# A change to a kernel

A Trainium2 kernel in Tile. Each change is traced through the code before it is run; then its result is given, and at the end why.

## The inputs

From the reference program:

~~~python
kernel_name = 'mk_seq_preln_d2_jaxref_r8_b7c2e4'
~~~

The reference program's inputs, by name, type and shape:

~~~text
L0_attn_x: float32 [8, 1024, 128]
L0_attn_Wq: float32 [256, 128]
L0_attn_Wkv_down: float32 [64, 128]
L0_attn_Wk_up: float32 [256, 64]
L0_attn_Wv_up: float32 [256, 64]
L0_attn_Wo: float32 [128, 256]
L0_ffn_gate_w: float32 [14, 128]
L0_ffn_w1: float32 [14, 128, 256]
L0_ffn_b1: float32 [14, 256]
L0_ffn_w2: float32 [14, 256, 128]
L0_ffn_b2: float32 [14, 128]
L1_attn_Wq: float32 [128, 128]
L1_attn_Wk: float32 [128, 128]
L1_attn_Wv: float32 [128, 128]
L1_attn_Wo: float32 [128, 128]
L1_ffn_router_w: float32 [8, 128]
L1_ffn_W1: float32 [8, 128, 512]
L1_ffn_b1: float32 [8, 512]
L1_ffn_W2: float32 [8, 512, 128]
L1_ffn_b2: float32 [8, 128]
~~~

## The kernel

This version passes the check below. Parts that the changes do not touch are left out, as marked.

~~~python
from contextlib import ExitStack
from types import SimpleNamespace
import concourse.bass as bass
import concourse.tile as tile
from concourse import mybir
from concourse._compat import with_exitstack
F32 = mybir.dt.float32
BF16 = mybir.dt.bfloat16
U32 = mybir.dt.uint32
AF = mybir.ActivationFunctionType
ALU = mybir.AluOpType
AX = mybir.AxisListType
PSUM = bass.MemoryType.PSUM
P = 128
NB = 8
T = 1024
D = 128
CPB = T // P
NCHUNK = NB * CPB
# ... lines 20 to 25 left out
CAP0 = NB * T
TW0 = 256
TI0 = TW0 // P
NT0 = 2 * NB * T // TW0 + E0
# ... lines 30 to 37 left out
PAIR = 2
NPAIR = NCHUNK // PAIR
FEPS = 1e-6
E1, F1 = 8, 512
# ... lines 42 to 46 left out
CPK = BLK // P
NBLK = NB * T // BLK
NT1 = NB * T // TW0 + E1
ROWS1 = E1 * REG0 + TW0
# ... lines 51 to 66 left out
):
    nc = tc.nc
    keep = ctx.enter_context(tc.tile_pool(name="keep", bufs=1))
    stat = ctx.enter_context(tc.tile_pool(name="stat", bufs=2))
    xs = []
    for b in range(NB):
# ... lines 73 to 88 left out
    xT = [None] * NB
    mvs = [keep.tile([P, CPB, 2], F32, name=f"mv{b}", tag=f"mv{b}") for b in range(NB)]
    rstds = [keep.tile([P, CPB], F32, name=f"rs{b}", tag=f"rs{b}") for b in range(NB)]
    def probabilities(b, w_sb, ne, psum, ptag):
        lg = psum.tile([P, CPB, ne], F32, name="lg", tag=ptag)
# ... lines 94 to 97 left out
        shape = [P, CPB, ne]
        mx = stat.tile([P, CPB], F32, name="mx")
        nc.vector.tensor_reduce(mx, lg, AX.X, ALU.max)
        pr = stat.tile(shape, F32, name="pr", tag=f"pr{ne}")
        nc.vector.tensor_tensor(pr, lg, mx.unsqueeze(2).to_broadcast(shape), ALU.subtract)
        nc.scalar.activation(pr, pr, AF.Exp)
        sm = stat.tile([P, CPB], F32, name="sm")
        nc.vector.tensor_reduce(sm, pr, AX.X, ALU.add)
        nc.vector.reciprocal(sm, sm)
        nc.vector.tensor_tensor(pr, pr, sm.unsqueeze(2).to_broadcast(shape), ALU.mult)
        return pr
    def first_of_largest(pr, ne, indices, oh, fi):
        shape = [P, CPB, ne]
        pm = stat.tile([P, CPB], F32, name="pm")
        nc.vector.tensor_reduce(pm, pr, AX.X, ALU.max)
        cand = stat.tile(shape, F32, name="cand", tag=f"cand{ne}")
        nc.vector.tensor_tensor(cand, pr, pm.unsqueeze(2).to_broadcast(shape), ALU.is_equal)
        nc.vector.scalar_tensor_tensor(
            cand, cand, -NOT_AN_EXPERT, indices.unsqueeze(1).to_broadcast(shape), ALU.mult, ALU.add
        )
        nc.vector.tensor_reduce(fi, cand, AX.X, ALU.min)
        nc.vector.tensor_tensor(oh, cand, fi.unsqueeze(2).to_broadcast(shape), ALU.is_equal)
        return pm
    def expert_tables(tab, psum, ptag, counts, ne, nt):
        tot = psum.tile([P, ne], F32, name="tot", tag=ptag)
        nc.tensor.matmul(tot, lhsT=ones, rhs=counts, start=True, stop=True)
        per = CAP0 // TW0
        grid = tab.tile([P, ne, per], F32, name="grid")
        nc.vector.tensor_tensor(
            grid, tot.unsqueeze(2).to_broadcast([P, ne, per]),
            cst[:, C_TW:C_TW + per].unsqueeze(1).to_broadcast([P, ne, per]), ALU.is_gt,
        )
        tiles = tab.tile([P, ne], F32, name="tiles")
        nc.vector.tensor_reduce(tiles, grid, AX.X, ALU.add)
        upto = tab.tile([P, ne], F32, name="upto")
        nc.vector.tensor_tensor_scan(upto, ones[:, :ne], tiles, 0.0, ALU.mult, ALU.add)
        jshape = [1, nt, ne]
        past = tab.tile(jshape, F32, name="past")
        nc.vector.tensor_tensor(
# ... lines 137 to 147 stand in the diff
        nc.vector.memset(lead[:, ne:], float(ne * REG0))
# ... lines 149 to 161 stand in the diff
        def value(j):
            if j not in held:
                n = min(6, nt - j)
                _, values = nc.values_load_multi_w_load_instructions(
                    table[0:1, j:j + n], engines=[engine], min_val=0, max_val=top,
                    skip_runtime_bounds_check_because="the table is clamped where it is made",
                )
                held.update(zip(range(j, j + n), values))
            return held.pop(j)
        return value
    layer0 = ctx.enter_context(ExitStack())
    routes = layer0.enter_context(tc.tile_pool(name="routes", bufs=1))
    dram = ctx.enter_context(tc.tile_pool(name="dram", bufs=1, space=bass.MemoryType.DRAM))
    rows_in = dram.tile([ROWS0, D], F32, name="rows_in")
    rows_out = dram.tile([NT0 * TW0, D], F32, name="rows_out")
    chosen = routes.tile([P, 2, NB, CPB], F32, name="chosen")
    shares = routes.tile([P, 2, NB, CPB], F32, name="shares")
    ranks = routes.tile([P, 2, NB, CPB], F32, name="ranks")
    counts = routes.tile([P, E0], F32, name="counts")
    nc.gpsimd.memset(counts, 0.0)
    found = routes.tile([P, NB, 2, CPB], U32, name="found")
    layer0w = ctx.enter_context(ExitStack())
    blob = layer0w.enter_context(tc.tile_pool(name="blob", bufs=1)).tile([P, E0, B_END], F32, name="blob")
    with ExitStack() as ph:
        wts = ph.enter_context(tc.tile_pool(name="a_w", bufs=1))
        work = ph.enter_context(tc.tile_pool(name="a_work", bufs=2))
        stat0 = ph.enter_context(tc.tile_pool(name="a_stat", bufs=2))
        sc = ph.enter_context(tc.tile_pool(name="a_sc", bufs=3, space=PSUM))
        big = ph.enter_context(tc.tile_pool(name="a_big", bufs=3, space=PSUM))
        pvd = ph.enter_context(tc.tile_pool(name="a_pvd", bufs=1, space=PSUM))
        ph.enter_context(tc.manual_schedule(
            engines={mybir.EngineType.PE, mybir.EngineType.DVE, mybir.EngineType.Activation}
# ... lines 194 to 210 left out
        def load_rest():
            for b in range(1, NB):
# ... lines 213 to 216 left out
            pinned(
# ... lines 218 to 221 left out
                in_=nil.unsqueeze(1).to_broadcast([P, E0, TI0 * D]),
# ... lines 223 to 231 left out
        class Norm:
            def __init__(self, b, c0, n, xn, xt):
                self.b, self.c0, self.n, self.xn, self.xt = b, c0, n, xn, xt
                self.off = stat0.tile([P, n], F32, name=f"off{n}", bufs=3)
                self.st = stat0.tile([P, n, 6], F32, name=f"bnst{n}", bufs=2)
            def stats(self, i, n=2):
                for j in range(i, i + n):
                    nc.vector.bn_stats(self.st[:, j, :], xs[self.b][:, self.c0 + j, :])
                for j in range(i, i + n):
                    nc.vector.bn_aggr(mvs[self.b][:, self.c0 + j, :], self.st[:, j, :])
            def power(self):
                cs = slice(self.c0, self.c0 + self.n)
# ... lines 244 to 246 left out
            def offset(self):
                cs = slice(self.c0, self.c0 + self.n)
                nc.vector.scalar_tensor_tensor(
                    self.off, mvs[self.b][:, cs, 0], -1.0, rstds[self.b][:, cs], ALU.mult, ALU.mult
                )
            def scaled(self, i, shared=False):
                for j in (i, i + 1):
                    c = self.c0 + j
                    if shared and j % 2:
                        nc.vector.tensor_scalar(
                            self.xn[:, c, :], xs[self.b][:, c, :], mvs[self.b][:, c, 0:1],
                            rstds[self.b][:, c:c + 1], ALU.subtract, ALU.mult,
# ... lines 259 to 264 left out
            def turned(self, i, n=CPK):
                tp = bank((P, n, P), "tp")
                for j in range(n):
                    nc.tensor.transpose(tp[:, j, :], self.xn[:, self.c0 + i + j, :], ident)
                c = self.c0 + i
                nc.scalar.copy(self.xt[:, c * P:(c + n) * P], tp.rearrange("p c t -> p (c t)"))
# ... lines 271 to 297 left out
        def largest(n, qc, kb, hp, pools=(big, big)):
# ... lines 299 to 301 left out
            for h, pool in zip((2 * hp, 2 * hp + 1), pools):
# ... lines 303 to 308 left out
                nc.vector.tensor_reduce(nmps[n][:, h, qc, kb:kb + 1], ps, AX.X, ALU.max, negate=True)
        spreading = []
        def spread(n, qb):
            nm = stat0.tile([P, 4, CPK], F32, name="nm")
            spreading.append((n, qb, nm))
            nc.vector.tensor_reduce(nm, nmps[n][:, :, qb * CPK:(qb + 1) * CPK, :], AX.X, ALU.min)
# ... lines 315 to 343 left out
        def weigh(n, qb, kc, e, den, half=None):
# ... lines 345 to 349 left out
            for h in range(4):
                c0 = (4 * g + h) * HD0
                nc.tensor.matmul(
                    vds[key][32 * h:32 * h + 32, cols],
                    lhsT=ones[:, :HD0] if den else vs[b][:, kc, c0:c0 + HD0], rhs=e[:, h, cols],
                    start=kc == (1 if den else 0), stop=kc == CPB - 1 and half != 0,
                )
        def settle(n, qb, pieces):
# ... lines 358 to 363 left out
            w = BLK // pieces
            def divide(i):
                cols = slice(i * w, (i + 1) * w)
                nc.vector.reciprocal(s[:, cols], s[:, cols])
                pinned(
                    nc.gpsimd.tensor_tensor,
                    out_b[:, g, qb * BLK + i * w:qb * BLK + (i + 1) * w], top[:, cols], s[:, cols], ALU.mult,
                )
            return [lambda i=i: divide(i) for i in range(pieces)]
# ... lines 373 to 376 left out
        moving = []
# ... lines 378 to 380 left out
        class Finish:
            def __init__(self, b, c0, n):
                self.b, self.c0, self.n = b, c0, n
                self.shape = [P, n, E0]
                self.flat = "p c e -> p (c e)"
            def project(self, i, n=CPK):
                b, c0 = self.b, self.c0 + i
                ps = bank((P, n, D), "op")
                for j in range(n):
                    c = c0 + j
# ... lines 391 to 395 left out
                xv = xs[b][:, c0:c0 + n, :]
                nc.vector.tensor_tensor(xv, ps, xv, ALU.add)
            def norm(self):
# ... lines 399 to 403 left out
                return Norm(b, self.c0, self.n, self.xn, xT[b])
            def tile(self, name, shape=None, **kw):
                return stat0.tile([P, CPB, *(shape or self.shape)[2:]], F32, name=name, **kw)[:, :self.n]
            def logits(self):
                lg = bank(self.shape, "lg")
                for j in range(self.n):
                    c = self.c0 + j
                    nc.tensor.matmul(
                        lg[:, j, :], lhsT=xT[self.b][:, c * P:(c + 1) * P], rhs=gate_sb, start=True, stop=True
                    )
                mx = self.tile("mx", [P, self.n])
                nc.vector.tensor_reduce(mx, lg, AX.X, ALU.max)
                self.pr = self.tile("pr")
                nc.vector.tensor_tensor(
                    self.pr, lg, mx.unsqueeze(2).to_broadcast(self.shape), ALU.subtract
                )
            def exponentials(self):
                nc.scalar.activation(self.pr, self.pr, AF.Exp)
            def softmax(self):
                sm = self.tile("sm", [P, self.n])
                nc.vector.tensor_reduce(sm, self.pr, AX.X, ALU.add)
                nc.vector.reciprocal(sm, sm)
                nc.vector.tensor_tensor(
                    self.pr, self.pr, sm.unsqueeze(2).to_broadcast(self.shape), ALU.mult
                )
            def candidates(self, pr):
                pm = self.tile("pm", [P, self.n], bufs=4)
                nc.vector.tensor_reduce(pm, pr, AX.X, ALU.max)
                cand = self.tile("cand")
                nc.vector.tensor_tensor(cand, pr, pm.unsqueeze(2).to_broadcast(self.shape), ALU.is_equal)
                nc.vector.scalar_tensor_tensor(
                    cand, cand, -NOT_AN_EXPERT,
                    cst[:, C_I14:C_I14 + E0].unsqueeze(1).to_broadcast(self.shape), ALU.mult, ALU.add,
                )
                return pm, cand
            def choose(self, k, cand):
                fi = chosen[:, k, self.b, self.c0:self.c0 + self.n]
                nc.vector.tensor_reduce(fi, cand, AX.X, ALU.min)
                oh = self.tile(f"oh{k}_", bufs=2 - k)
                nc.vector.tensor_tensor(oh, cand, fi.unsqueeze(2).to_broadcast(self.shape), ALU.is_equal)
                return oh
            def first(self):
                self.p1, self.cand = self.candidates(self.pr)
            def second(self):
                self.oh1 = self.choose(0, self.cand)
                rest = self.tile("rest", bufs=1)
                nc.vector.scalar_tensor_tensor(rest, self.oh1, -2.0, self.pr, ALU.mult, ALU.add)
# ... lines 451 to 453 left out
            def fourth(self):
                self.oh2 = self.choose(1, self.cand)
            def weights(self):
# ... lines 457 to 460 left out
                for k, p in enumerate((self.p1, self.p2)):
                    nc.vector.tensor_tensor(shares[:, k, self.b, self.c0:self.c0 + self.n], p, s, ALU.mult)
            def count(self):
                n = self.n
                both, ahead = (
                    stat0.tile([P, E0, CPB + 1], F32, name=name, bufs=1) for name in ("both", "ahead")
                )
                if n < CPB:
                    nc.vector.memset(both, 0.0)
                nc.vector.tensor_copy(both[:, :, 0], counts)
                nc.vector.tensor_tensor(
                    both[:, :, 1:n + 1].rearrange("p e c -> p c e"), self.oh1, self.oh2, ALU.add
                )
                flat = "p e c -> p (e c)"
                nc.vector.tensor_tensor_scan(
                    ahead.rearrange(flat), restart.rearrange(flat), both.rearrange(flat), 0.0, ALU.mult, ALU.add
                )
                nc.vector.tensor_copy(counts, ahead[:, :, CPB])
                self.both, self.ahead = both[:, :, 1:n + 1], ahead[:, :, :n]
            def rank(self):
                ps = bank([P, E0, self.n], "rk")
                nc.tensor.matmul(
                    ps.rearrange("p e c -> p (e c)"), lhsT=below, rhs=self.both, start=True, stop=False
                )
                nc.tensor.matmul(
                    ps.rearrange("p e c -> p (e c)"), lhsT=ones, rhs=self.ahead, start=False, stop=True
                )
                self.picks = []
                for oh in (self.oh1, self.oh2):
                    pick = self.tile("cand")
                    nc.vector.tensor_tensor(pick, ps.rearrange("p e c -> p c e"), oh, ALU.mult)
                    self.picks.append(pick)
            def places(self):
                n, b, c0 = self.n, self.b, self.c0
                at = stat0.tile([P, 2, CPB], U32, name="at")
                for k in range(2):
                    mine = ranks[:, k, b, c0:c0 + n]
                    nc.vector.tensor_reduce(mine, self.picks[k], AX.X, ALU.add)
                    to = self.tile("to", [P, n])
                    nc.vector.scalar_tensor_tensor(
                        to, chosen[:, k, b, c0:c0 + n], float(REG0), mine, ALU.mult, ALU.add
                    )
                    nc.vector.tensor_scalar(at[:, k, :n], to, float(TW0), None, ALU.add)
                xn = self.xn
                def move(j, k):
                    ins = nc.gpsimd.indirect_dma_start(
                        out=rows_in, out_offset=bass.IndirectOffsetOnAxis(ap=at[:, k, j:j + 1], axis=0),
                        in_=xn[:, c0 + j, :], in_offset=None,
# ... lines 509 to 512 left out
                moving.extend(lambda j=j, k=k: move(j, k) for j in range(n) for k in range(2))
            def choice(self):
                return [
                    self.logits, self.exponentials, self.softmax, self.first, self.second, self.third,
                    self.fourth, self.count, self.rank, self.places, self.weights,
                ]
        blocks = [(n, qb) for n in range(2 * NB - 2) for qb in range(2)]
        blocks += [(2 * NB - 2, 0), (2 * NB - 1, 0), (2 * NB - 2, 1), (2 * NB - 1, 1)]
# ... lines 521 to 529 left out
        norms = [Norm(0, c0, CPK, xn, xT[0]) for c0 in (0, CPK)]
        for f in norms:
            f.stats(0, CPK)
            f.power()
        for f in norms:
            f.offset()
            for i in range(0, CPK, 2):
                f.scaled(i, shared=True)
            f.turned(0)
# ... lines 539 to 555 left out
        for h, piece in enumerate(beside):
            todo[h].append(piece)
        def at(h, f, *args):
            todo[h].append(lambda: f(*args))
        def normalised(h0, norm, stats, power, offset, scaled, turned):
# ... lines 561 to 611 left out
        for n, qb in blocks:
            for kc in range(CPB):
                for hp in range(2):
# ... lines 615 to 643 left out
                    if hp == 1:
                        weighing = (n, qb, kc, e)
                        if kc % 2 == 0:
                            first = e
# ... lines 648 to 681 left out
        for piece in f.choice():
            piece()
        for piece in moving:
# ... lines 685 to 696 left out
    counts1 = keep.tile([P, E1], F32, name="counts1")
# ... lines 698 to 729 left out
    with ExitStack() as ph:
        tab = ph.enter_context(tc.tile_pool(name="b_tab", bufs=1, reuse_waits="tile"))
        work = ph.enter_context(tc.tile_pool(name="b_work", bufs=2, reuse_waits="tile"))
        px = ph.enter_context(tc.tile_pool(name="b_px", bufs=2, space=PSUM, reuse_waits="tile"))
        ph_ps = ph.enter_context(tc.tile_pool(name="b_ph", bufs=4, space=PSUM, reuse_waits="tile"))
        py_ps = ph.enter_context(tc.tile_pool(name="b_py", bufs=2, space=PSUM, reuse_waits="tile"))
# ... lines 736 to 751 left out
            ps = px.tile([P, TI0, P], F32, name="px")
# ... lines 753 to 760 left out
                ps = ph_ps.tile([P, TW0], F32, name="ph")
# ... lines 762 to 767 left out
            ps = py_ps.tile([P, TI0, D], F32, name="py")
# ... lines 769 to 782 left out
        with tc.manual_schedule(
            engines={mybir.EngineType.PE, mybir.EngineType.DVE, mybir.EngineType.SP}
# ... lines 785 to 805 left out
        for b in range(NB):
            for k in range(2):
                pick = work.tile(shape, F32, name="pick")
                nc.vector.tensor_tensor(
                    pick, chosen[:, k, b, :].unsqueeze(2).to_broadcast(shape),
                    cst[:, C_J:C_J + E0].unsqueeze(1).to_broadcast(shape), ALU.is_equal,
                )
                nc.vector.tensor_tensor(pick, pick, tables0.base.unsqueeze(1).to_broadcast(shape), ALU.mult)
                to = work.tile([P, CPB], F32, name="to")
                nc.vector.tensor_reduce(to, pick, AX.X, ALU.add)
                nc.vector.tensor_tensor(found[:, b, k, :], ranks[:, k, b, :], to, ALU.subtract)
    layer0w.close()
    pv = keep.tile([P, E1, NCHUNK], F32, name="pv")
    late = ctx.enter_context(tc.tile_pool(name="late", bufs=1))
    blob_1 = late.tile([P, E1, L_END], F32, name="blob_1")
    where1 = late.tile([P, NCHUNK], U32, name="where1")
    with ExitStack() as ph:
        work = ph.enter_context(tc.tile_pool(name="c_work", bufs=2))
        pa = ph.enter_context(tc.tile_pool(name="c_pa", bufs=4, space=PSUM))
        stat1 = ph.enter_context(tc.tile_pool(name="c_stat", bufs=2))
        pk = ph.enter_context(tc.tile_pool(name="c_pk", bufs=1, space=PSUM))
        pm = ph.enter_context(tc.tile_pool(name="c_pm", bufs=3, space=PSUM))
        ph.enter_context(tc.manual_schedule(
            engines={mybir.EngineType.PE, mybir.EngineType.DVE, mybir.EngineType.Activation}
# ... lines 830 to 840 left out
        def stats(p):
            x1 = tokens_of(p)
            st = stat1.tile([P, PAIR, 6], F32, name="bnst1")
            mv = stat1.tile([P, PAIR, 2], F32, name="mv1", bufs=6)
            for i in range(PAIR):
                nc.vector.bn_stats(st[:, i, :], x1[:, i, :])
                nc.vector.bn_aggr(mv[:, i, :], st[:, i, :])
            ve = stat1.tile([P, PAIR], F32, name="ve1")
            nc.vector.tensor_scalar(ve, mv[:, :, 1], LN_EPS, None, ALU.add)
            rs = stat1.tile([P, PAIR], F32, name="rs1", bufs=6)
            tc.keep_in_program_order(nc.gpsimd.tensor_tensor(rs, ve, mhalf[:, :PAIR], ALU.pow))
            norms[p] = mv, rs
        def offset(p):
            mv, rs = norms[p]
            off = stat1.tile([P, PAIR], F32, name="off", bufs=4)
            nc.vector.scalar_tensor_tensor(off, mv[:, :, 0], -1.0, rs, ALU.mult, ALU.mult)
            norms[p] = off, rs
# ... lines 858 to 895 left out
        def combine(p, i):
            b, cs = at_pair(p)
            acc, c = accs[p], cs.start + i
            nc.vector.scalar_tensor_tensor(
                acc[:, i, :], gots[p][:, i, 1, :], shares[:, 1, b, c:c + 1], acc[:, i, :], ALU.mult, ALU.add
# ... lines 901 to 943 left out
        def advance(p, i, s):
# ... lines 945 to 955 left out
            nc.vector.tensor_tensor(state, sums[0], blockdiag, ALU.mult)
            n = 2 * i + s + 1
            states[p + n // 4, n % 4 // 2, n % 2] = state
        def scores1(p):
# ... lines 960 to 963 left out
            for g in range(2):
                nc.tensor.matmul(
                    ps[g].rearrange(flat), lhsT=low.rearrange("t s j -> t (s j)"),
                    rhs=later.unsqueeze(1).to_broadcast([SUB, PAIR * 4, SUB]), start=True, stop=True,
# ... lines 968 to 977 left out
            for g in range(4):
                if g >= 2:
                    nc.vector.tensor_tensor(
                        am[:, g].rearrange(flat), ps[g].rearrange(flat),
                        causal.unsqueeze(1).to_broadcast(shape), ALU.mult,
# ... lines 983 to 985 left out
        def within(p):
            oT = pm.tile([P, PAIR, 2, 2, SUB], F32, name="oT", tag="pm")
            am = ams.pop(p)
            for i in range(PAIR):
                for j in range(4):
                    hi, lo = divmod(j, 2)
                    for g in range(4):
                        last = nc.tensor.matmul(
                            oT[32 * g:32 * g + 32, i, hi, lo, :],
                            lhsT=vas[p % 4][:, H1 * i + 8 * lo + 4 * hi + g].rearrange("p s m -> p (s m)"),
                            rhs=am[:, g, i, j, :], start=True, stop=True,
                        )
            products[:] = [last.ins.name]
            oTs[p] = work.tile([P, PAIR, 2, 2 * SUB], F32, name="oTs")
            nc.scalar.copy(oTs[p], oT.rearrange("p c r l t -> p c r (l t)"))
        def turned(p):
# ... lines 1002 to 1017 left out
        def divide(p):
            o = os_.pop(p)
            z = work.tile([P, PAIR * H1], F32, name="z")
            nc.vector.tensor_scalar(z, o.rearrange("p c r g s m -> p (c r g s) m")[:, :, HD1], FEPS, None, ALU.add)
            nc.vector.reciprocal(z, z)
            atts[p] = att = work.tile([P, PAIR, 2, 8, HD1], F32, name="att")
            for i in range(PAIR):
                nc.vector.tensor_tensor(
                    att[:, i].rearrange("p s r m -> p r s m"),
                    o[:, i].rearrange("p r g s m -> p (r g) s m")[:, :, :, :HD1],
                    z[:, H1 * i:H1 * i + H1].rearrange("p (r s) -> p r s", s=2).unsqueeze(3).to_broadcast(
                        [P, 8, 2, HD1]
                    ),
                    ALU.mult,
                )
        def att_transposed(p):
            att = atts[p]
            tp = pm.tile([P, PAIR, P], F32, name="tp", tag="pm")
            for i in range(PAIR):
                nc.tensor.transpose(tp[:, i, :], att[:, i].rearrange("p s r m -> p (s r m)"), ident)
            atts[p] = work.tile([P, PAIR, 2, SUB], F32, name="attT")
            nc.scalar.copy(atts[p], tp.rearrange("p c (l t) -> p c l t", l=2))
        def project_out(p):
            attT = atts.pop(p)
            py = pm.tile([P, PAIR, D], F32, name="py", tag="pm")
            for i in range(PAIR):
                for lo in range(2):
                    for r, s in halves():
                        nc.tensor.matmul(
                            py[r, i, :], lhsT=attT[r, i, lo, :], rhs=wo_sb[r, lo, :],
                            start=lo == 0, stop=lo == 1,
                        )
            nc.vector.tensor_tensor(tokens_of(p), py, tokens_of(p), ALU.add)
        def back_norm(p):
            b, cs = at_pair(p)
            if p % PPB == 0:
                xT2s[b] = work.tile([P, T], F32, name="xT2", bufs=1)
            normalise(rows[b][:, cs, :D], p)
        def back_transposed(p):
            b, cs = at_pair(p)
            transposed(xT2s[b][:, cs.start * P:cs.stop * P], rows[b][:, cs, :D])
        moving = []
        class Route:
            def __init__(self, b, c0, n):
                self.b, self.c0, self.n = b, c0, n
                self.shape = [P, n, E1]
            def tile(self, name, shape=None):
                return stat1.tile([P, CPB, *(shape or self.shape)[2:]], F32, name=name, bufs=1)[:, :self.n]
            def logits(self):
                lg = pm.tile(self.shape, F32, name="lg", tag="pm")
                for j in range(self.n):
                    c = self.c0 + j
                    nc.tensor.matmul(
                        lg[:, j, :], lhsT=xT2s[self.b][:, c * P:(c + 1) * P], rhs=router_sb, start=True, stop=True
                    )
                mx = self.tile("mx1", [P, self.n])
                nc.vector.tensor_reduce(mx, lg, AX.X, ALU.max)
                self.pr = self.tile("pr1")
                nc.vector.tensor_tensor(
                    self.pr, lg, mx.unsqueeze(2).to_broadcast(self.shape), ALU.subtract
                )
            def exponentials(self):
                nc.scalar.activation(self.pr, self.pr, AF.Exp)
            def softmax(self):
                sm = self.tile("sm1", [P, self.n])
                nc.vector.tensor_reduce(sm, self.pr, AX.X, ALU.add)
                nc.vector.reciprocal(sm, sm)
                nc.vector.tensor_tensor(
                    self.pr, self.pr, sm.unsqueeze(2).to_broadcast(self.shape), ALU.mult
                )
            def first(self):
                self.top = self.tile("top", [P, self.n])
                nc.vector.tensor_reduce(self.top, self.pr, AX.X, ALU.max)
                self.cand = self.tile("cand1")
                nc.vector.tensor_tensor(
                    self.cand, self.pr, self.top.unsqueeze(2).to_broadcast(self.shape), ALU.is_equal
                )
                nc.vector.scalar_tensor_tensor(
                    self.cand, self.cand, -NOT_AN_EXPERT,
                    cst[:, C_I8:C_I8 + E1].unsqueeze(1).to_broadcast(self.shape), ALU.mult, ALU.add,
                )
            def choose(self):
                self.which = self.tile("which", [P, self.n])
                nc.vector.tensor_reduce(self.which, self.cand, AX.X, ALU.min)
                self.oh = self.tile("oh")
                nc.vector.tensor_tensor(
                    self.oh, self.cand, self.which.unsqueeze(2).to_broadcast(self.shape), ALU.is_equal
                )
            def count(self):
                n = self.n
                mine, ahead = (stat1.tile([P, E1, CPB + 1], F32, name=name, bufs=1) for name in ("mine", "ahead1"))
                if n < CPB:
                    nc.vector.memset(mine, 0.0)
                nc.vector.tensor_copy(mine[:, :, 0], counts1)
                nc.vector.tensor_copy(mine[:, :, 1:n + 1].rearrange("p e c -> p c e"), self.oh)
                flat = "p e c -> p (e c)"
                nc.vector.tensor_tensor_scan(
                    ahead.rearrange(flat), restart1.rearrange(flat), mine.rearrange(flat), 0.0, ALU.mult, ALU.add
                )
                nc.vector.tensor_copy(counts1, ahead[:, :, CPB])
                self.mine, self.ahead = mine[:, :, 1:n + 1], ahead[:, :, :n]
            def rank(self):
                ps = pm.tile([P, E1, self.n], F32, name="rk", tag="pm")
                flat = "p e c -> p (e c)"
                nc.tensor.matmul(ps.rearrange(flat), lhsT=below, rhs=self.mine, start=True, stop=False)
                nc.tensor.matmul(ps.rearrange(flat), lhsT=ones, rhs=self.ahead, start=False, stop=True)
                self.pick = self.tile("cand1")
                nc.vector.tensor_tensor(self.pick, ps.rearrange("p e c -> p c e"), self.oh, ALU.mult)
            def places(self):
                b, c0, n = self.b, self.c0, self.n
                to = self.tile("to1", [P, n])
                nc.vector.tensor_reduce(to, self.pick, AX.X, ALU.add)
                nc.vector.scalar_tensor_tensor(to, self.which, float(REG0), to, ALU.mult, ALU.add)
                cs = slice(b * CPB + c0, b * CPB + c0 + n)
                nc.vector.tensor_scalar(where1[:, cs], to, float(TW0), None, ALU.add)
                moving.extend(lambda c=c: move(rows[b], where1[:, b * CPB:(b + 1) * CPB], c) for c in range(c0, c0 + n))
            def keep_top(self):
                c0 = self.b * CPB + self.c0
                nc.vector.tensor_tensor(
                    pv[:, :, c0:c0 + self.n].rearrange("p e c -> p c e"), self.oh,
                    self.top.unsqueeze(2).to_broadcast(self.shape), ALU.mult,
                )
# ... lines 1140 to 1150 left out
            )
            tc.add_manual_dep(
                ins, last.name, mybir.DependencyInfo(mybir.DependencyClass.NoSync, mybir.DependencyReason.DATA),
                reason="the order of issue",
            )
        gathered = [0]
        def gather_to(n):
            for h in range(gathered[0], min(n, PAIR * NPAIR)):
                gather(*divmod(h, PAIR))
            gathered[0] = max(n, gathered[0])
        def stage(p, f, *args):
            if 0 <= p < NPAIR:
                f(p, *args)
        def scatter(n):
            for _ in range(n):
                if moving:
                    moving.pop(0)()
        def combined(p):
            weigh1(p)
            combine(p, 0)
            combine(p, 1)
            stats(p)
        slots = {}
        def planned(t, r, plan):
            pieces = (
                r.logits, r.exponentials, r.softmax, r.first, r.choose, r.count, r.rank, r.places, r.keep_top,
            )
            for f, (n, slot) in zip(pieces, plan):
                slots.setdefault((t + n, slot), []).append(f)
        for b in range(NB - 2):
            planned(PPB * b + PPB + 2, Route(b, 0, CPB), (
# ... lines 1182 to 1193 stand in the diff
        gather_to(4)
        combined(0)
        gather_to(6)
        offset(0)
        front_norm(0)
        front_transposed(0)
        combined(1)
        gather_to(8)
        front_project(0)
        combined(2)
        gather_to(9)
        offset(1)
        front_norm(1)
# ... lines 1207 to 1213 stand in the diff
            stage(t + 3, combine, 0)
            stage(t, scores1)
# ... lines 1216 to 1230 stand in the diff
            stage(t, advance, 0, 1)
            pieces(t, 1)
            stage(t - 1, turned)
            stage(t - 1, divide)
            stage(t + 3, offset)
# ... lines 1236 to 1241 stand in the diff
                for e in range(2 * t, 2 * t + 2):
                    store_nil(e)
            elif t < E1 // 2 + E1:
# ... lines 1245 to 1265 stand in the diff
                r = row_of1(j)
                t = work.tile([P, TI0, RW1], F32, name="xr", bufs=6)
                nc.sync.dma_start(
                    out=t.rearrange("p i d -> p (i d)"),
                    in_=rows1[bass.ds(r, TW0), :].rearrange("(p i) d -> p (i d)", i=TI0),
                )
                return t
            def stage1(j):
                e = expert_of1(j)
                t = work.tile([P, 1, L_END], F32, name="wt", bufs=3)
                nc.vector.tensor_copy(t, blob_1[:, bass.ds(e, 1), :])
                return t[:, 0, :]
            def turn1(t):
                ps = px.tile([P, TI0, P], F32, name="px")
                for i in range(TI0):
                    nc.tensor.transpose(ps[:, i, :], t[:, i, :D], ident)
                xt = work.tile([P, TW0], F32, name="xt", bufs=3)
                nc.vector.tensor_copy(xt, ps.rearrange("p i t -> p (i t)"))
                return xt
            def hidden1(w, xt):
                g = work.tile([P, K1, TW0], F32, name="g", bufs=3)
                for k in range(K1):
                    ps = ph_ps.tile([P, TW0], F32, name="ph")
                    nc.tensor.matmul(
                        ps, lhsT=w[:, L_W1 + k * P:L_W1 + (k + 1) * P], rhs=xt, start=True, stop=True
                    )
                    nc.scalar.activation(g[:, k, :], ps, AF.Relu, bias=w[:, L_B1 + k:L_B1 + k + 1])
                return g
            def output1(t, w, g):
                ps = py_ps.tile([P, TI0, D], F32, name="py")
                for i in range(TI0):
# ... lines 1297 to 1304 left out
                nc.vector.tensor_tensor(
                    y, ps, w[:, L_B2:L_B2 + D].unsqueeze(1).to_broadcast([P, TI0, D]), ALU.add
                )
                nc.vector.tensor_tensor(y, y, t[:, :, D:2 * D], ALU.add)
                for i in range(TI0):
                    ins = nc.gpsimd.indirect_dma_start(
                        out=out_rows, out_offset=bass.IndirectOffsetOnAxis(ap=at[:, i:i + 1], axis=0),
                        in_=y[:, i, :], in_offset=None, bounds_check=NB * T - 1, oob_is_err=False,
# ... lines 1313 to 1315 left out
            with tc.manual_schedule(
                engines={mybir.EngineType.PE, mybir.EngineType.DVE, mybir.EngineType.SP}
            ):
# ... lines 1319 to 1321 left out
                for j in range(NT1):
                    if j + 4 < NT1:
# ... lines 1324 to 1332 left out
        crowd = nc.values_load(
            over, min_val=0, max_val=NB * T,
# ... lines 1335 to 1342 left out
def dropped(ph, tc, nc, v):
    res = ph.enter_context(tc.tile_pool(name="e_res", bufs=1))
    work = ph.enter_context(tc.tile_pool(name="e_work", bufs=2))
    psum = ph.enter_context(tc.tile_pool(name="e_ps", bufs=2, space=PSUM))
    ones, pv = v.ones, v.pv
    full = [P, E1, NCHUNK]
    thr = res.tile([P, E1], F32, name="thr")
    nc.vector.memset(thr, 0.0)
    cmp = res.tile(full, F32, name="cmp")
    def wide(t):
        return t.unsqueeze(2).to_broadcast(full)
    def count(t):
        n = work.tile([P, E1], F32, name="n")
        nc.vector.tensor_reduce(n, t, AX.X, ALU.add)
        ps = psum.tile([P, E1], F32, name="pc", tag="pc")
        nc.tensor.matmul(ps, lhsT=ones, rhs=n, start=True, stop=True)
        return ps
    for i in range(STEPS1):
        bit = 0.5 ** i
        cand = work.tile([P, E1], F32, name="candidate")
        nc.vector.tensor_scalar(cand, thr, bit, None, ALU.add)
        nc.vector.tensor_tensor(cmp, pv, wide(cand), ALU.is_ge)
        up = work.tile([P, E1], F32, name="up")
        nc.vector.tensor_scalar(up, count(cmp), float(CAP1), bit, ALU.is_ge, ALU.mult)
        nc.vector.tensor_tensor(thr, thr, up, ALU.add)
    above = res.tile(full, F32, name="above")
    nc.vector.tensor_tensor(above, pv, wide(thr), ALU.is_gt)
    room = work.tile([P, E1], F32, name="room")
    nc.vector.tensor_scalar(room, count(above), -1.0, float(CAP1), ALU.mult, ALU.add)
    at = res.tile(full, F32, name="at")
    nc.vector.tensor_tensor(at, pv, wide(thr), ALU.is_equal)
    flat = "p e c -> p (e c)"
    before = psum.tile(full, F32, name="pc", tag="pc")
    nc.tensor.matmul(before.rearrange(flat), lhsT=v.below, rhs=at.rearrange(flat), start=True, stop=True)
    total = psum.tile(full, F32, name="pc", tag="pc")
    nc.tensor.matmul(total.rearrange(flat), lhsT=ones, rhs=at.rearrange(flat), start=True, stop=True)
    nc.vector.tensor_copy(cmp, v.scanmask.unsqueeze(1).to_broadcast(full))
    rank = res.tile(full, F32, name="rank")
    nc.vector.tensor_tensor_scan(
        rank.rearrange(flat), cmp.rearrange(flat), total.rearrange(flat), 0.0, ALU.mult, ALU.add
    )
    nc.vector.tensor_tensor(rank, rank, total, ALU.subtract)
    nc.vector.tensor_tensor(rank, before, rank, ALU.add)
    nc.vector.tensor_tensor(rank, rank, wide(room), ALU.is_lt)
    nc.vector.tensor_tensor(at, at, rank, ALU.mult)
    nc.vector.tensor_tensor(above, above, at, ALU.add)
    nc.vector.tensor_scalar(cmp, pv, 0.0, None, ALU.is_gt)
    nc.vector.tensor_tensor(above, above, cmp, ALU.mult)
    kept = res.tile([P, NCHUNK], F32, name="kept")
    nc.vector.tensor_reduce(kept, above.rearrange("p e c -> p c e"), AX.X, ALU.add)
    to = res.tile([P, NCHUNK], F32, name="to_d")
    nc.vector.scalar_tensor_tensor(to, kept, float(NB * T), v.tok, ALU.mult, ALU.add)
# ... lines 1395 to 1397 left out
    for blk in range(NBLK):
# ... lines 1399 to 1411 left out
        for k in range(K1):
            ps = psum.tile([P, BLK], F32, name="ph")
            nc.tensor.matmul(ps, lhsT=w[:, L_W1 + k * P:L_W1 + (k + 1) * P], rhs=xt, start=True, stop=True)
            nc.scalar.activation(g[:, k, :], ps, AF.Relu, bias=w[:, L_B1 + k:L_B1 + k + 1])
        py = psum.tile([P, CPK, D], F32, name="py")
# ... lines 1417 to 1423 left out
        nc.vector.tensor_tensor(
            y, py, w[:, L_B2:L_B2 + D].unsqueeze(1).to_broadcast([P, CPK, D]), ALU.add
        )
        nc.vector.tensor_tensor(y, y, row[:, :, D:2 * D], ALU.add)
        for i in range(CPK):
            c = blk * CPK + i
            nc.gpsimd.indirect_dma_start(
                out=v.out_rows, out_offset=bass.IndirectOffsetOnAxis(ap=rows[:, c:c + 1], axis=0),
                in_=y[:, i, :], in_offset=None, bounds_check=NB * T - 1, oob_is_err=False,
            )
def _constants(np):
# ... lines 1435 to 1446 left out
    c[:, C_I8:C_I8 + E1] = np.arange(E1) + NOT_AN_EXPERT
# ... lines 1448 to 1453 left out
def kernel(**inputs):
# ... lines 1455 to 1458 left out
    given = {
# ... lines 1460 to 1487 left out
        "blob1": np.concatenate(
            [
                a["L1_ffn_W1"].transpose(1, 0, 2),
                a["L1_ffn_W2"].reshape(E1, K1, P, D).transpose(2, 0, 1, 3).reshape(P, E1, K1 * D),
                a["L1_ffn_b1"].reshape(E1, K1, P).transpose(2, 0, 1),
                np.broadcast_to(a["L1_ffn_b2"], (P, E1, D)),
# ... lines 1494 to 1504 left out
    args.append(nc.dram_tensor("out_x", (NB, T, D), F32, kind="ExternalOutput").ap())
# ... lines 1506 to 1509 left out
~~~

## The check

Each version is built for the chip and then run in the instruction-level simulator with its race detector on. The run must end, and the outputs must be finite and agree with the reference within bounds. A version can fail by a data race, a semaphore race, a deadlock, NaN or inf, wrong values, a read of memory that it has not written, or a refusal by the build. The simulator fills memory that was never written with NaN and refuses most reads of bytes that still belong to an earlier tile. Tile gives a tile its slot at its first write; tiles of one tag take their slots in the order in which the code first writes them, while other ready work may be reordered; a deadlock over slots is found when the kernel is built. The race detector takes semaphore waits and drains, with what follows from them, as order. Queue order serves between TensorE's matmuls and transposes, except in the row-tile case below; on another engine it does not order a compute instruction's write after an earlier compute instruction's read, whatever the distance. It also counts as data races, when nothing orders them, two engines on one PSUM bank and 32-partition quadrant, reads included; two matmuls from different row tiles of one tiling mode into one bank and quadrant; and two Pool instructions in which different Q7 cores both read or both write the same 16 partitions, the cores being counted from each operand's start partition. A wait on an engine's compute instruction covers its earlier compute instructions. Most reads of SBUF or PSUM bytes last written under another tensor's name are refused, padding included.

## Change 1, to the kernel above

~~~diff
--- before.py
+++ after.py
@@ -137,11 +137,6 @@
             past, upto[0:1].unsqueeze(1).to_broadcast(jshape),
             cst[0:1, C_J:C_J + nt].unsqueeze(2).to_broadcast(jshape), ALU.is_le,
         )
-        ej = tab.tile([1, nt], F32, name="ej")
-        nc.vector.tensor_reduce(ej, past, AX.X, ALU.add)
-        nc.vector.tensor_scalar(ej, ej, float(ne - 1), None, ALU.min)
-        exp_j = tab.tile([1, nt], mybir.dt.int32, name="exp_j")
-        nc.vector.tensor_copy(exp_j, ej)
         base = tab.tile([P, ne], F32, name="base")
         nc.vector.scalar_tensor_tensor(base, upto, float(-TW0), tot, ALU.mult, ALU.add)
         lead = tab.tile([P, ne + 1], F32, name="lead")
@@ -149,13 +144,19 @@
         nc.vector.tensor_tensor(lead[:, :ne], base, cst[:, C_E0:C_E0 + ne], ALU.add)
         hop = tab.tile([P, ne], F32, name="hop")
         nc.vector.tensor_tensor(hop, lead[:, 1:], lead[:, :ne], ALU.subtract)
-        nc.vector.tensor_tensor(past, past, hop[0:1].unsqueeze(1).to_broadcast(jshape), ALU.mult)
+        hops = tab.tile(jshape, F32, name="hops")
+        nc.vector.tensor_tensor(hops, past, hop[0:1].unsqueeze(1).to_broadcast(jshape), ALU.mult)
         rj = tab.tile([1, nt], F32, name="rj")
-        nc.vector.tensor_reduce(rj, past, AX.X, ALU.add)
+        nc.vector.tensor_reduce(rj, hops, AX.X, ALU.add)
         nc.vector.scalar_tensor_tensor(rj, cst[0:1, C_J:C_J + nt], float(TW0), rj, ALU.mult, ALU.add)
         nc.vector.tensor_scalar(rj, rj, lead[0:1, 0:1], float(ne * REG0), ALU.add, ALU.min)
         row_j = tab.tile([1, nt], mybir.dt.int32, name="row_j")
         nc.vector.tensor_copy(row_j, rj)
+        ej = tab.tile([1, nt], F32, name="ej")
+        nc.vector.tensor_reduce(ej, past, AX.X, ALU.add)
+        nc.vector.tensor_scalar(ej, ej, float(ne - 1), None, ALU.min)
+        exp_j = tab.tile([1, nt], mybir.dt.int32, name="exp_j")
+        nc.vector.tensor_copy(exp_j, ej)
         return SimpleNamespace(exp_j=exp_j, row_j=row_j, base=base, tot=tot)
     def looked_up(table, nt, engine, top):
         held = {}
@@ -1182,12 +1183,8 @@
                 (0, 2), (1, 0), (1, 1), (1, 1), (2, 0), (2, 1), (3, 0), (3, 1), (3, 1),
             ))
         planned(NPAIR - 2, Route(NB - 2, 0, CPB), (
-            (0, 2), (1, 0), (1, 1), (1, 1), (1, 1), (1, 1), (2, 0), (2, 1), (2, 1),
+            (0, 2), (0, 2), (1, -1), (1, -1), (1, -1), (1, -1), (1, 0), (1, 1), (1, 2),
         ))
-        planned(NPAIR, Route(NB - 1, 0, CPB // 2), (
-            (0, 2), (1, 2), (1, 2), (1, 2), (2, 0), (2, 0), (2, 0), (2, 0), (2, 0),
-        ))
-        planned(NPAIR + 2, Route(NB - 1, CPB // 2, CPB // 2), ((0, 2),) * 9)
         def pieces(t, slot):
             for f in slots.pop((t, slot), ()):
                 f()
@@ -1207,7 +1204,7 @@
         front_transposed(1)
         offset(2)
         store_nil(E1)
-        for t in range(NPAIR + 3):
+        for t in range(NPAIR):
             stage(t + 3, weigh1)
             stage(t, keys_values)
             stage(t + 2, front_norm)
@@ -1216,15 +1213,17 @@
             stage(t - 1, advance, 1, 1)
             stage(t - 1, within)
             stage(t - 3, offset)
+            pieces(t, -1)
             gather_to(12 + 2 * t if t > 2 else (10, 13, 16)[t])
-            scatter(1)
+            scattered = 1 if 12 + 2 * t < PAIR * NPAIR else 2
+            scatter(scattered)
             stage(t + 2, front_transposed)
             stage(t - 2, att_transposed)
             stage(t + 3, combine, 1)
             stage(t, advance, 0, 0)
             stage(t + 3, stats)
             gather_to(13 + 2 * t if t > 2 else (11, 14, 17)[t])
-            scatter(1 if t < NPAIR else 8)
+            scatter(scattered)
             stage(t - 3, back_norm)
             pieces(t, 0)
             stage(t + 1, front_project)
@@ -1236,6 +1235,8 @@
             stage(t - 3, back_transposed)
             stage(t - 2, project_out)
             stage(t, advance, 1, 0)
+            if t == NPAIR - 1:
+                scatter(5)
             stage(t - 2, stats)
             pieces(t, 2)
             if t < E1 // 2:
@@ -1245,21 +1246,62 @@
                 e = t - E1 // 2
                 nc.scalar.dma_start(out=blob_1[:, e, :], in_=blob1[:, e, :])
         assert not slots
-        for piece in moving:
-            piece()
+        p = NPAIR - 1
+        within(p)
+        att_transposed(p - 1)
+        offset(p - 2)
+        back_norm(p - 2)
+        scatter(3)
+        turned(p)
+        divide(p)
+        project_out(p - 1)
+        back_transposed(p - 2)
+        stats(p - 1)
+        att_transposed(p)
+        project_out(p)
+        stats(p)
+        offset(p - 1)
+        back_norm(p - 1)
+        first, second = (Route(NB - 1, c0, CPB // 2) for c0 in (0, CPB // 2))
+        first.logits()
+        first.exponentials()
+        offset(p)
+        back_norm(p)
+        back_transposed(p - 1)
+        first.softmax()
+        first.first()
+        first.choose()
+        first.count()
+        back_transposed(p)
+        second.logits()
+        second.exponentials()
+        first.rank()
+        first.places()
+        scatter(4)
+        first.keep_top()
+        second.softmax()
+        second.first()
+        second.choose()
+        second.count()
+        second.rank()
+        second.places()
+        scatter(4)
+        assert not moving
+        second.keep_top()
     out_rows = out.rearrange("b t d -> (b t) d")
     with ExitStack() as ph:
-        tab = ph.enter_context(tc.tile_pool(name="d_tab", bufs=1))
+        tab = ph.enter_context(tc.tile_pool(name="d_tab", bufs=1, reuse_waits="tile"))
         over = tab.tile([1, 1], mybir.dt.int32, name="over")
         with ExitStack() as main:
-            work = main.enter_context(tc.tile_pool(name="d_work", bufs=2))
-            px = main.enter_context(tc.tile_pool(name="d_px", bufs=2, space=PSUM))
-            ph_ps = main.enter_context(tc.tile_pool(name="d_ph", bufs=4, space=PSUM))
-            py_ps = main.enter_context(tc.tile_pool(name="d_py", bufs=2, space=PSUM))
-            tables = expert_tables(tab, px, "px", counts1, E1, NT1)
-            most = tab.tile([1, 1], F32, name="most")
-            nc.vector.tensor_reduce(most, tables.tot[0:1, 1:], AX.X, ALU.max)
-            nc.vector.tensor_copy(over, most)
+            work = main.enter_context(tc.tile_pool(name="d_work", bufs=2, reuse_waits="tile"))
+            px = main.enter_context(tc.tile_pool(name="d_px", bufs=2, space=PSUM, reuse_waits="tile"))
+            ph_ps = main.enter_context(tc.tile_pool(name="d_ph", bufs=4, space=PSUM, reuse_waits="tile"))
+            py_ps = main.enter_context(tc.tile_pool(name="d_py", bufs=2, space=PSUM, reuse_waits="tile"))
+            with tc.manual_schedule(engines={mybir.EngineType.PE, mybir.EngineType.DVE}):
+                tables = expert_tables(tab, px, "px", counts1, E1, NT1)
+                most = tab.tile([1, 1], F32, name="most")
+                nc.vector.tensor_reduce(most, tables.tot[0:1, 1:], AX.X, ALU.max)
+                nc.vector.tensor_copy(over, most)
             row_of1 = looked_up(tables.row_j, NT1, mybir.EngineType.SP, E1 * REG0)
             expert_of1 = looked_up(tables.exp_j, NT1, mybir.EngineType.DVE, E1 - 1)
             def fetch1(j):
~~~

### Trace

1. The diff, hunk by hunk.
   - `expert_tables`: the block making `ej`/`exp_j` moves after `row_j`. A new tile `hops` of `[1, nt, ne]` F32 in pool `tab` receives the product that formerly overwrote `past`.
   - Plans: `Route(NB - 2)` gets new slots, slot -1 included. The two half routes of batch 7 leave the plan.
   - The loop becomes `range(NPAIR)`. `pieces(t, -1)`, `scattered` and a `scatter(5)` at the last trip are added.
   - The drain of `moving` becomes a hand-written epilogue. It touches tag "pm" (3 PSUM slots), the `stat1` tiles with `bufs=1`, `xT2`, `rows`, `where1`, `counts1` and `pv`.
   - Phase d: its pools get `reuse_waits="tile"`, and `expert_tables` runs under `manual_schedule` for PE and DVE.

2. `hops`: who writes it before it is read? `nc.vector.tensor_tensor(hops, past, ...)` covers the whole tile, and `nc.vector.tensor_reduce(rj, hops, ...)` reads it next. `past` now stays a 0/1 mask, so the later `tensor_reduce(ej, past, AX.X, ALU.add)` counts the same ones as before. An unmodified `past` is required there, and the new tile supplies it. Both inputs start at partition 0 in SBUF, so the Vector operands are in one quadrant. The size for layer 1 is 40·8·4 = 1280 bytes per partition. For layer 0, `nt` is 64 + E0. E0's definition is left out; if the name `C_I14` gives 14, the size is 78·14·4 = 4368 bytes. The full space total cannot be formed from the printed lines. The values of `exp_j` and `row_j` are unchanged.

3. Do all planned slots empty before `assert not slots`? NPAIR = 64/2 = 32. Taking PPB as 4 (8 chunks, 2 per pair), batch 5 starts at t = 26 and ends at t = 29. The batch 6 plan starts at 30. It puts logits and exponentials at (30, 2); softmax, first, choose and count at (31, -1); rank at (31, 0); places at (31, 1); keep_top at (31, 2). The last trip is t = 31, and slots -1, 0, 1 and 2 are all visited in that order. The assertion holds.

4. Batch 6 logits read `xT2s[6]`, pairs 24 to 27. At t = 30, `stage(t - 3, back_transposed)` handles pair 27 and stands before `pieces(t, 2)`. `xT2` has `bufs=1`. The tile for batch 7 is created at `back_norm(28)`, t = 31, and first written by `back_transposed(28)`, after the logits of batch 6 were issued. The slot can be released.

5. Which stages are lost when the loop stops at t = 31? Done by then: `within` to 30, `att_transposed` to 29, `turned` and `divide` to 30, `project_out` and `stats` of the back norm to 29, and `offset`, `back_norm`, `back_transposed` to 28. The epilogue supplies `within(31)`, `att_transposed(30)` and `(31)`, `turned(31)`, `divide(31)`, `project_out(30)` and `(31)`, `stats(30)` and `(31)`, and the norm trio for 29, 30, 31. Each appears once.

6. The remaining lost stage is `advance(31, 1, 1)`. Is its product needed? `n = 2*1 + 1 + 1 = 4`, so the key is `(p + 1, 0, 0)`, that is pair 32, which does not exist. The states for pair 31 come from `advance(30, 1, 1)` at t = 31 and from `advance(31, 0, 0)`, `(0, 1)`, `(1, 0)` in the same trip. `turned(31)` comes afterwards. Some lines of `advance` are left out; on the printed ones nothing waits for the dropped state.

7. Order inside the epilogue. `att_transposed(30)` precedes `divide(31)`; `project_out(30)` precedes `att_transposed(31)`; `stats(31)` follows `project_out(31)`; each `offset` precedes its `back_norm`. `first.logits()` reads chunks 0 to 3, pairs 28 and 29. Pair 28 was transposed in the loop, and pair 29 by `back_transposed(p - 2)`. `second.logits()` reads pairs 30 and 31, and both transposes stand above it. No unwritten column of `xT2` is read.

8. Can the single-buffer tiles of the two routes lock up? `second.logits` rewrites `mx1` and `pr1`; the last readers for the first half are in `first.logits` and `first.first`, both earlier. `first.rank` takes `cand1` after `choose` consumed the candidates. `first.keep_top` reads `oh` and `top` before `second.first` and `second.choose` write them. `which` is last read in `first.places`. `mine` and `ahead1` are last read by the matmuls of `first.rank`, before `second.count`. Batch 6's `keep_top` at (31, 2) precedes all of these. Every new owner comes after the old owner's last reader in program order, so no cycle forms.

9. Tag "pm", three slots: `oT`, `tp`, `py`, `lg` and `rk` are each evacuated by the copy or Vector operations directly after their matmuls. No two of them need to stay open across a later allocation, so in-order PE, ACT and DVE progress. The inside of `transposed` is left out.

10. Prefix counts: batch 6 updates `counts1` at (31, -1), then `first.count`, then `second.count`. Order 6, 7a, 7b is the order of tokens. For n = 4, the memset of `mine` supplies the columns after index 4.

11. Moves, eight per batch. Batch 5's places at (29, 1) give 8, and trips 30 and 31 take 4 each because 12 + 2t ≥ 64. Earlier, batch 0's eight appear at t = 9, and two per trip over 10 to 13 clear them. Batch 4's appear at t = 25 and go in 26 and 27. Batch 6's appear at (31, 1); `scatter(5)` stands later in that trip, then `scatter(3)` takes the rest. The halves add 4 and 4, each followed by `scatter(4)`. `assert not moving` holds.

12. Could a move read an unfinished row? `first.places` comes after `back_norm(31)` and `project_out(31)`, so all of `rows[7]` is written earlier in program order, and Tile orders the DMA after those writers. `where1` is written in `places` before each move.

13. Phase d: could tile-grain reuse waits leave old accesses unordered? The pools of phase b already use the same argument with the same shapes. More to the point, a wait per overlapped tile still covers every accessor of that tile that Tile sees. PSUM remains 2 + 4 + 2 = 8 banks. `tot` holds one "px" slot until `most`, the last reader, which is issued before `turn1` uses the tag.

14. Under the new `manual_schedule`, PE writes `tot` first, DVE follows in program order, and `exp_j`, `row_j` and `over` are all written before `looked_up` or `values_load` reads them. The two manual blocks are sequential, not nested. Rebinding `p`, `first` and `second` hits no closure still in use in the printed lines.

15. Forecast: no fault found. The riskiest new access is the second half's reuse of the single-buffer `top` and `oh`, closed by `first.keep_top()` standing before `second.softmax()`. Residual risk lies in the unseen SBUF total of layer 0 and in the left-out parts of `advance` and `move`.

Verdict before the run: it passes the check (chance of passing: 86 in 100).

### Result

The version passed the check.

## Why change 1 passed

A near version deadlocked:

~~~text
DeadlockException: Deadlock detected!
Tile top_22887 (needed by I-22888, InstTensorReduce from kernel.py::1091) is waiting for a slot of tag 'top' (without tag= or offset=, a tile's tag is its name) of pool 'c_stat' (bufs=1); all of that tag's slots are held by top_22832.
If the tiles on a line above must be live at the same time, raise bufs= for their tag or give some of them another tag.
  line 1548, in kernel: with tile.TileContext(nc) as tc:
~~~

From that version to this one:

~~~diff
--- before.py
+++ after.py
@@ -1279,4 +1279,5 @@
         first.places()
         scatter(4)
+        first.keep_top()
         second.softmax()
         second.first()
@@ -1287,5 +1288,4 @@
         scatter(4)
         assert not moving
-        first.keep_top()
         second.keep_top()
     out_rows = out.rearrange("b t d -> (b t) d")
~~~

The easiest place to break was the hand-written tail, where two half-batch routes share single-buffer tiles. `Route.tile` makes most of them with `bufs=1` in `stat1`, which is pool `c_stat`. `first.first()` writes `top`, and its last reader is `first.keep_top()`. `second.first()` then needs the same slot.

This version puts `first.keep_top()` after `scatter(4)` and before `second.softmax()`. The old `top` can therefore be released before the new one is first written. The same line also retires `oh` ahead of `second.choose()`.

The near version called `first.keep_top()` only after `assert not moving`, behind all of the second half except its own `keep_top`. Its message says that `top_22887`, needed by the reduce I-22888, waits for a slot of tag `top`, held by `top_22832`. That reduce is in `second.first()`. The releasing reader stood behind it in the code, and both are DVE work under the `manual_schedule` of this phase.

The rule combines the code (`bufs=1`), the message, and the check's statement that a tile takes its slot at its first write. The build found the cycle, so the near version gave no program. A conflict on `oh` there is likely but not run, since the message stops at `top`.

On a chip. No chip run of this version is shown, and a pass in the simulator leaves that open.

The trace in hindsight. Step 8 decided it: "`first.keep_top` reads `oh` and `top` before `second.first` and `second.choose` write them". Step 15 named that same reuse as the riskiest, and the near version's message confirms it for `top`.

Step 13 is false in "with the same shapes": the printed PSUM tiles match, but the tables use E0 against E1 columns.

Step 13's claim about what `reuse_waits="tile"` covers was a guess. Steps 6 and 9 rested partly on left-out lines of `advance`, `turned` and `transposed`; step 2's total could not be formed. The pass settles these for the check.

To carry over. When pieces of two routes that share `bufs=1` tiles are interleaved by hand, list the last reader of each tile in the first route and check that it is issued before the second route's first write of that tag.
